# A change to a kernel

A Trainium2 kernel in raw Bass. Each change is traced through the code before it is run; then its result is given, and at the end why.

## The kernel

This version passes the check below. Parts that the changes do not touch are left out, as marked.

~~~python
from contextlib import ExitStack
import concourse.bass as bass
from concourse import mybir
P = 128
F32 = mybir.dt.float32
BF16 = mybir.dt.bfloat16
I32 = mybir.dt.int32
U32 = mybir.dt.uint32
U8 = mybir.dt.uint8
ALU = mybir.AluOpType
ACT = mybir.ActivationFunctionType
AX = mybir.AxisListType.X
EPS = 1e-5
# ... lines 14 to 20 stand in the diff
        sem = self.nc.alloc_semaphore(name=name)
        self.stage_sems.append(sem)
        return sem
# ... lines 24 to 28 left out
    def end_stage(self):
        clear(self, self.stage_sems + self.pool_dma_sems)
        for sem in self.stage_sems:
            self.nc.release_semaphore(sem)
        self.stage_sems = []
        self.pool_dma_used = 0
def rest(k, eng, sem, value):
    eng.wait_ge(sem, value)
def hold(k, eng, sem, value):
    eng.wait_ge(sem, value)
    eng.sem_inc(k.s_seen, 1)
def prime(k, eng, sems):
    for sem in sems:
        eng.dma_start(k.primed[k.n_primed:k.n_primed + 1], k.zero[0:1, 0:16]).then_inc(sem, 16)
        k.n_primed += 1
class Chain:
    def __init__(self, eng, sem, k=None, first=0, wait=rest):
        self.eng, self.sem, self.k, self.n, self.first, self.wait = eng, sem, k, 0, first, wait
    def __call__(self, ins):
        self.n += 1
        ins.then_inc(self.sem, 1)
        self.wait(self.k, self.eng, self.sem, self.first + self.n)
class LayerNorm:
    def __init__(self, k, sb):
        self.k = k
        self.s_step, self.s_var, self.s_std = (k.sem(n) for n in ("ln_step", "ln_var", "ln_std"))
        self.stats, self.mv, self.rstd = sb("ln_stats", [P, 6], F32), sb("ln_mv", [P, 2], F32), sb("ln_rstd", [P, 2], F32)
    def rows(self, v, t, x, out):
        k, rstd = self.k, self.rstd
        link = Chain(v, self.s_step, k, 3 * t, hold)
        link(v.bn_stats(self.stats[:], x))
        v.bn_aggr(self.mv[:], self.stats[:]).then_inc(self.s_var, 1)
        rest(k, v, self.s_std, t + 1)
        link(v.reciprocal(rstd[:, 1:2], rstd[:, 0:1]))
        link(v.tensor_scalar(out, x, self.mv[:, 0:1], rstd[:, 1:2], ALU.subtract, ALU.mult))
# ... lines 64 to 85 left out
def stage_edges(k, x, src, dst, etype):
    nc, NG = k.nc, k.NG
    H = NG // 2
# ... lines 89 to 91 left out
        k.sem(n) for n in ("e_fill", "e_ld", "e_cv", "e_tp", "e_ev", "e_dv", "e_pe", "e_pad"))
    with ExitStack() as st:
        sb = lambda n, s, d: st.enter_context(nc.sbuf_tensor(n, s, d))
# ... lines 95 to 100 left out
        t1 = sb("e_t1", [P, NG * PER], F32)
        t2 = sb("e_t2", [P, NG * PER], F32)
# ... lines 103 to 105 left out
        with nc.Block() as block:
            @block.gpsimd
            def _(pool):
                pool.memset(raw[:, 0], -1).then_inc(s_fill, 1)
                pool.memset(raw[:, 1:3], 0).then_inc(s_fill, 1)
                pool.memset(zpad[:], 0.0).then_inc(s_fill, 1)
            @block.sync
            def _(sp):
                sp.wait_ge(s_fill, 3)
                n = 0
                for a, v in enumerate((dst, src, etype)):
                    rows = v[0:full * EG].rearrange("(g e) -> g e", e=EG)
# ... lines 118 to 133 left out
                per = k.EX * k.CS * k.D // P // 8
                rows = k.buf[0:k.EX * k.CS].rearrange("(b p a) d -> b p (a d)", p=P, b=8)
# ... lines 136 to 200 left out
                def _(pool):
                    pool.iota(k.win_i[:], pattern=[[1, 1]], base=0, channel_multiplier=0).then_inc(k.s_win, 1)
                    pool.wait_ge(k.s_win, 1)
                @block.vector
                def _(v):
                    v.wait_ge(k.s_win, 1)
                    v.tensor_scalar(k.rel[:], k.dstf[:], k.win_f[:, 0:1], None, ALU.subtract).then_inc(k.s_win, 1)
                    v.wait_ge(k.s_win, 2)
                    v.tensor_scalar(k.win_f[:], k.win_f[:], float(WIN), None, ALU.add).then_inc(k.s_win, 1)
                    v.wait_ge(k.s_win, 3)
# ... lines 211 to 221 left out
def stage_degrees(k):
# ... lines 223 to 225 left out
    with ExitStack() as st:
        sb = lambda n, s, d: st.enter_context(nc.sbuf_tensor(n, s, d))
# ... lines 228 to 230 left out
        def run(fixed):
# ... lines 232 to 244 left out
                    def add(g, u):
                        at = (v.value_load(k.base[0:1, bass.ds(g, 1)], min_val=0, max_val=k.NP - WIN)
                              if fixed is None else fixed)
                        v.wait_ge(s_mm, g + 1)
                        v.wait_ge(s_add, g + 2)
                        v.tensor_tensor(k.degT[:, bass.ds(at, WIN)], k.degT[:, bass.ds(at, WIN)],
                                        ps[:, u, 0:WIN], ALU.add).then_inc(s_add, 1)
# ... lines 252 to 276 left out
            def _(v):
                link = Chain(v, k.sem("d_z"))
                link(v.memset(k.degT[:], 0.0))
                link(v.memset(k.win_f[:], 0.0))
# ... lines 281 to 285 left out
            def _(pe):
                for t in range(k.NT):
                    mm = pe.matmul(psr[:, t:t + 1], k.degT[:, t * P:(t + 1) * P], k.ones[0:k.R, 0:1],
                                   start=True, stop=True)
                mm.then_inc(s_row, 1)
            @block.scalar
            def _(act):
                act.wait_ge(s_c, 1)
                act.activation(k.dinv[:], k.dinv[:], ACT.Sqrt).then_inc(s_rt, 1)
            @block.vector
            def _(v):
                link = Chain(v, s_c)
                v.wait_ge(s_row, 1)
                link(v.tensor_scalar(k.dinv[:], psr[:, 0:k.NT], 1.0, None, ALU.add))
                v.wait_ge(s_rt, 1)
                link(v.reciprocal(k.dinv[:], k.dinv[:]))
                link(v.tensor_scalar(k.degT[:], k.degT[:], 1.0, None, ALU.max))
                link(v.reciprocal(k.degT[:], k.degT[:]))
def stage_relations(k, W_r, W0_w, W0_b):
    nc, D, R = k.nc, k.D, k.R
    NC = R * D // 512
    nm = ("r_w", "r_w0", "r_w0t", "r_w0c", "r_x0", "r_x1", "r_ln", "r_xn", "r_tp", "r_xt", "r_mm",
# ... lines 308 to 310 left out
    s_x, s_h, s_o = (s_x0, s_x1), (s_h0, s_h1), (s_o0, s_o1)
    with ExitStack() as st:
        sb = lambda n, s, d: st.enter_context(nc.sbuf_tensor(n, s, d))
        ps_ = lambda n, s: st.enter_context(nc.psum_tensor(n, s, F32))
# ... lines 315 to 328 left out
        with nc.Block() as block:
# ... lines 330 to 340 left out
            def _(v):
# ... lines 342 to 370 left out
                last = k.NT // 2 - 1
# ... lines 372 to 439 left out
    nc, D, NG = k.nc, k.D, k.NG
# ... lines 441 to 446 left out
        sb = lambda n, s, d: st.enter_context(nc.sbuf_tensor(name + n, s, d))
# ... lines 448 to 453 left out
        psw = st.enter_context(nc.psum_tensor(name + "psw", [P, 2, 512], F32))
# ... lines 455 to 509 left out
                    def add(g, u):
                        at = (v.value_load(k.base[0:1, bass.ds(g, 1)], min_val=0, max_val=k.NP - WIN)
                              if fixed is None else fixed)
                        v.wait_ge(s_mm, g + 3)
                        v.wait_ge(s_add, g + 2)
                        v.tensor_tensor(k.accT[:, :, bass.ds(at, WIN)], k.accT[:, :, bass.ds(at, WIN)],
                                        ps[:, u, :, 0:WIN], ALU.add).then_inc(s_add, 1)
# ... lines 517 to 572 left out
            def _(v):
                link = Chain(v, k.sem(name + "z"))
                link(v.memset(k.accT[:], 0.0))
                link(v.memset(k.win_f[:], 0.0))
        for_windows(k, name, run)
def stage_route(k, gate_w, gate_b):
    nc, D, NT, EX = k.nc, k.D, k.NT, k.EX
    (s_cs, s_cx, s_ld, s_x0, s_x1, s_tp, s_add, s_ln, s_xn, s_t2, s_xt, s_lg, s_lc, s_st, s_o0, s_o1, s_rt, s_ex, s_pe) = (
        (k.pool_dma_sem if n in ("o0", "o1") else k.sem)("g_" + n) for n in ("cs", "cx", "ld", "x0", "x1", "tp", "add", "ln", "xn", "t2", "xt", "lg", "lc", "st",
                                  "o0", "o1", "rt", "ex", "pe"))
    s_x, s_o = (s_x0, s_x1), (s_o0, s_o1)
    with ExitStack() as st:
        sb = lambda n, s, d=F32: st.enter_context(nc.sbuf_tensor("g_" + n, s, d))
        ps_ = lambda n, s: st.enter_context(nc.psum_tensor("g_" + n, s, F32))
# ... lines 587 to 591 left out
        xb = sb("xb", [P, 2, D])
# ... lines 593 to 595 left out
        lg = sb("lg", [P, NT, EX])
        psa = ps_("psa", [P, 2, 2, 256])
        pst = ps_("pst", [P, 2, 2, 256])
        psl = ps_("psl", [P, 2, 512])
        with nc.Block() as block:
            @block.sync
            def _(sp):
                sp.dma_start(gw[:], gate_w.rearrange("(k p) e -> p k e", p=P)).then_inc(s_ld, 16)
                sp.dma_start(gb[:], gate_b.partition_broadcast(P)).then_inc(s_ld, 16)
                with sp.Fori(0, NT // 2) as i:
                    for u in range(2):
                        rest(k, sp, s_add, 2 * i + u + 1)
                        sp.dma_start(xb[:, u], k.x1[bass.ds((2 * i + u) * P, P)]).then_inc(s_x[u], 16)
# ... lines 609 to 686 left out
        mx, me, se, pick, val = (sb(n, [P, NT]) for n in ("mx", "me", "se", "pick", "val"))
        e_, eq, oh, cum, tot = (sb(n, [P, NT, EX]) for n in ("e", "eq", "oh", "cum", "tot"))
# ... lines 689 to 695 left out
            def _(pool):
                pool.iota(tok_i[:], pattern=[[P, NT]], base=EX * k.CS, channel_multiplier=1).then_inc(s_st, 1)
                pool.wait_ge(s_st, 1)
                pool.tensor_copy(tok[:], tok_i[:]).then_inc(s_st, 1)
                pool.wait_ge(s_st, 2)
            @block.scalar
            def _(act):
                act.wait_ge(s_rt, 2)
                act.activation(e_[:], e_[:], ACT.Exp).then_inc(s_ex, 1)
            @block.tensor
            def _(pe):
                pe.wait_ge(s_rt, 9)
                pe.matmul(psl[:, 0, 0:N8], k.upper[:], oh[:].rearrange("p t e -> p (t e)"), start=True, stop=True)
                pe.matmul(psl[:, 1, 0:N8], k.ones[:], oh[:].rearrange("p t e -> p (t e)"),
                          start=True, stop=True).then_inc(s_pe, 1)
# ... lines 711 to 765 left out
def stage_experts(k, w1, b1, w2, b2):
    nc, D, EX, CS = k.nc, k.D, k.EX, k.CS
    F = w1.shape[2]
    FB, TB = F // P, CS // P
    nm = ("b", "bt", "bc", "w0", "w1", "v0", "v1", "x0", "x1", "c0", "c1", "tp", "tc", "h", "hc", "y", "yc", "sc")
    S = {n: (k.pool_dma_sem if n == "sc" else k.sem)("x_" + n) for n in nm}
    s_w, s_v, s_x, s_c = ((S[a + "0"], S[a + "1"]) for a in ("w", "v", "x", "c"))
    with ExitStack() as st:
        sb = lambda n, s, d=F32: st.enter_context(nc.sbuf_tensor("x_" + n, s, d))
        ps_ = lambda n, s: st.enter_context(nc.psum_tensor("x_" + n, s, F32))
# ... lines 776 to 779 left out
        xT = sb("xT", [P, 2, CS])
        hT = sb("hT", [P, FB, CS])
        ys = sb("ys", [P, TB, D])
        pst, psh, psy = ps_("pst", [P, 2, 512]), ps_("psh", [P, 4, 512]), ps_("psy", [P, 2, 512])
# ... lines 784 to 875 left out
def stage_combine(k, W):
    nc, D, NT = k.nc, k.D, k.NT
    nm = ("w", "x0", "x1", "i", "y0", "y1", "m", "g", "a", "ln", "xn", "tp", "xt", "mm", "ev", "o0", "o1", "q0", "q1")
    S = {n: (k.pool_dma_sem if n in ("y0", "y1", "o0", "o1", "q0", "q1") else k.sem)("c_" + n) for n in nm}
    s_x, s_y, s_o, s_q = ((S[a + "0"], S[a + "1"]) for a in ("x", "y", "o", "q"))
    with ExitStack() as st:
        sb = lambda n, s, d=F32: st.enter_context(nc.sbuf_tensor("c_" + n, s, d))
        ps_ = lambda n, s: st.enter_context(nc.psum_tensor("c_" + n, s, F32))
        w = sb("w", [P, 2, D])
        big, small, none = sb("big", [P, D]), sb("small", [P, D]), sb("none", [P, D])
        xb, yr, xo = sb("xb", [P, 2, D]), sb("yr", [P, 2, D]), sb("xo", [P, 2, D])
# ... lines 887 to 891 left out
        with nc.Block() as block:
            @block.sync
            def _(sp):
                sp.dma_start(w[:], W.rearrange("(k p) o -> p k o", p=P)).then_inc(S["w"], 16)
                with sp.Fori(0, NT // 2) as i:
                    for u in range(2):
                        t = 2 * i + u
                        rest(k, sp, S["a"], t + 1)
                        sp.dma_start(xb[:, u], k.x1[bass.ds(t * P, P)]).then_inc(s_x[u], 16)
            @block.gpsimd
            def _(pool):
# ... lines 903 to 927 left out
                last = NT // 2 - 1
# ... lines 929 to 973 left out
                pe.sem_inc(S["tp"], 2)
# ... lines 975 to 988 left out
def stage_x3(k, b):
    nc, D, NT = k.nc, k.D, k.NT
    nm = ("cs", "b", "x0", "x1", "z0", "z1", "tp", "a", "q", "ln", "xn", "t2", "xt", "o0", "o1")
    S = {n: (k.pool_dma_sem if n in ("o0", "o1") else k.sem)("n_" + n) for n in nm}
    s_x, s_z, s_o = ((S[a + "0"], S[a + "1"]) for a in ("x", "z", "o"))
    with ExitStack() as st:
        sb = lambda n, s, d=F32: st.enter_context(nc.sbuf_tensor("n_" + n, s, d))
        ps_ = lambda n, s: st.enter_context(nc.psum_tensor("n_" + n, s, F32))
        bs = sb("bs", [P, D])
        xb, gb, xo, xn = (sb(n, [P, 2, D]) for n in ("xb", "gb", "xo", "xn"))
# ... lines 999 to 1003 left out
        with nc.Block() as block:
# ... lines 1005 to 1024 left out
            def _(pe):
                pe.sem_inc(S["t2"], 2)
                def sums(i, u):
                    t = 2 * i + u
                    rest(k, pe, S["cs"], t + 1)
                    rest(k, pe, S["a"], t + 1)
                    for kk in range(2):
                        mm = pe.transpose(psa[:, u, kk * P:(kk + 1) * P], stg[:, u, kk], k.ident[:])
                    mm.then_inc(S["tp"], 1)
# ... lines 1034 to 1071 left out
            def _(v):
                v.sem_inc(S["a"], 2)
                v.wait_ge(S["b"], 16)
                with v.Fori(0, NT // 2) as i:
                    for u in range(2):
# ... lines 1077 to 1080 left out
                        link = Chain(v, S["q"], k, t * Q)
                        link(v.tensor_tensor(z[:], psa[:, u, 0:D], gb[:, u], ALU.add))
                        link(v.scalar_tensor_tensor(out=z[:], in0=z[:], scalar=k.dinv[:, bass.ds(t, 1)], in1=bs[:],
                                                    op0=ALU.mult, op1=ALU.add))
                        link(v.scalar_tensor_tensor(out=z2[:], in0=z[:], scalar=0.2, in1=z[:],
                                                    op0=ALU.mult, op1=ALU.max))
                        rest(k, v, s_o[u], 16 * (i + 1))
                        link(v.tensor_tensor(xo[:, u], xb[:, u], z2[:], ALU.add))
                        v.sem_inc(S["a"], 1)
# ... lines 1090 to 1096 stand in the diff
    S = {n: k.sem("i_" + n) for n in nm}
    s_o = (S["o0"], S["o1"])
    with ExitStack() as st:
        sb = lambda n, s, d=F32: st.enter_context(nc.sbuf_tensor("i_" + n, s, d))
        ps_ = lambda n, s: st.enter_context(nc.psum_tensor("i_" + n, s, F32))
        wr = sb("wr", [P, 8, 2 * P])
        wT = sb("wT", [P, 2, 8, P])
        br = sb("br", [16, P])
# ... lines 1105 to 1111 stand in the diff
                sp.dma_start(wr[:], W_ih.rearrange("(g p) d -> p g d", p=P)).then_inc(S["w"], 16)
                sp.dma_start(br[0:8], b_ih.rearrange("(g p) -> g p", p=P)).then_inc(S["w"], 16)
                sp.dma_start(br[8:16], b_hh.rearrange("(g p) -> g p", p=P)).then_inc(S["w"], 16)
                prime(k, sp, s_o)
                with sp.Fori(0, L // 2) as i:
                    for u in range(2):
                        s = 2 * i + u
                        rest(k, sp, S["ea"], 4 * s + 8)
                        rest(k, sp, S["ed"], 4 * s + 8)
                        sp.dma_start(k.xp[bass.ds(s, 1)].rearrange("o p g c -> p (o g) c"), xs[:, u]).then_inc(s_o[u], 16)
                for s in s_o:
                    sp.wait_ge(s, 16 * (L // 2 + 1))
            @block.tensor
            def _(pe):
                pe.wait_ge(S["w"], 48)
                for n in range(8):
                    if n >= 2:
                        pe.wait_ge(S["wc"], n - 1)
                    for kk in range(2):
                        mm = pe.transpose(psw[:, n % 2, kk * P:(kk + 1) * P], wr[:, GATES[n], kk * P:(kk + 1) * P], k.ident[:])
                    mm.then_inc(S["wt"], 1)
                pe.wait_ge(S["wc"], 8)
                pe.transpose(psw[:, 0, 0:16], br[:], k.ident[0:16, 0:16]).then_inc(S["wt"], 1)
# ... lines 1135 to 1146 left out
            def _(act):
                act.wait_ge(S["bs"], 8)
                act.sem_inc(S["ea"], 4)
                with act.Fori(0, L // 2) as i:
                    for u in range(2):
                        s = 2 * i + u
                        rest(k, act, s_o[u], 16 * (i + 1))
                        for n in range(0, 8, 2):
                            rest(k, act, S["mm"], 8 * s + n + 1)
                            act.activation(xs[:, u, n], psm[:, n % 4, 0:C], ACT.Identity, bias=bsum[:, n:n + 1]
                                           ).then_inc(S["ea"], 1)
            @block.vector
            def _(v):
                for n in range(8):
                    v.wait_ge(S["wt"], n + 1)
                    v.tensor_copy(wT[:, :, n], psw[:, n % 2, 0:2 * P].rearrange("p (k t) -> p k t", k=2)).then_inc(S["wc"], 1)
                v.wait_ge(S["wt"], 9)
                v.tensor_copy(wr[:, 0, 0:8], psw[:, 0, 0:8]).then_inc(S["b"], 1)
                v.wait_ge(S["b"], 1)
                for n in range(8):
                    g = GATES[n]
                    v.tensor_tensor(bsum[:, n:n + 1], psw[:, 0, 8 + g:9 + g], wr[:, 0, g:g + 1], ALU.add).then_inc(S["bs"], 1)
                v.wait_ge(S["bs"], 8)
                v.sem_inc(S["ed"], 4)
                with v.Fori(0, L // 2) as i:
                    for u in range(2):
                        s = 2 * i + u
                        rest(k, v, s_o[u], 16 * (i + 1))
                        for n in range(1, 8, 2):
                            rest(k, v, S["mm"], 8 * s + n + 1)
                            v.tensor_scalar(xs[:, u, n], psm[:, n % 4, 0:C], bsum[:, n:n + 1], None, ALU.add
# ... lines 1178 to 1184 stand in the diff
    s_x = (S["x0"], S["x1"])
    sb = lambda n, s, d=F32: st.enter_context(nc.sbuf_tensor("l_" + n, s, d))
    ps_ = lambda n, s: st.enter_context(nc.psum_tensor("l_" + n, s, F32))
    k.hall = sb("hall", [P, L + 1, 2, C])
    with ExitStack() as st:
        wr = sb("wr", [P, 8, 2 * P])
        wT = sb("wT", [P, 2, 8, P])
# ... lines 1192 to 1198 stand in the diff
        tc = [sb(f"tc{x}", [P, 2, H]) for x in range(2)]
        moved = sb("moved", [P, 2, 2, C - 1])
        oks = sb("oks", [P, 2])
# ... lines 1202 to 1209 stand in the diff
                sp.dma_start(wr[:], W_hh.rearrange("(g p) d -> p g d", p=P)).then_inc(S["w"], 16)
            @block.tensor
            def _(pe):
                pe.wait_ge(S["w"], 16)
                for n in range(8):
                    if n >= 2:
                        pe.wait_ge(S["wc"], n - 1)
                    for kk in range(2):
                        mm = pe.transpose(psw[:, n % 2, kk * P:(kk + 1) * P], wr[:, GATES[n], kk * P:(kk + 1) * P], k.ident[:])
                    mm.then_inc(S["wt"], 1)
            @block.vector
            def _(v):
                link = Chain(v, S["z"])
                for n in range(8):
                    v.wait_ge(S["wt"], n + 1)
                    v.tensor_copy(wT[:, :, n], psw[:, n % 2, 0:2 * P].rearrange("p (k t) -> p k t", k=2)).then_inc(S["wc"], 1)
                link(v.memset(k.hall[:, 0], 0.0))
                link(v.memset(cell[:], 0.0))
                link(v.memset(cell0[:], 0.0))
        sems = [S[n] for n in nm[3:] if n != "z"]
        def sweep():
            with nc.Block() as block:
                @block.sync
                def _(sp):
# ... lines 1234 to 1311 stand in the diff
                def _(v):
                    link = Chain(v, S["q"])
                    link(v.tensor_tensor(moved[:, 0], k.hall[:, L, :, 0:C - 1], k.hall[:, 0, :, 1:C], ALU.subtract))
                    link(v.tensor_tensor(moved[:, 1], cell[:, :, 0:C - 1], cell0[:, :, 1:C], ALU.subtract))
                    link(v.tensor_tensor(moved[:], moved[:], moved[:], ALU.mult))
                    link(v.tensor_scalar(moved[:], moved[:], TOL * TOL, None, ALU.is_le))
                    link(v.tensor_reduce(oks[:, 0:1], moved[:].rearrange("p a k c -> p (a k c)"), AX, ALU.add))
                    v.wait_ge(S["pe"], 1)
                    link(v.tensor_scalar(okf[:], psk[0:1, 0:1], TOTAL - 0.5, None, ALU.is_lt))
                    link(v.tensor_copy(flag[:], okf[:]))
                    link(v.tensor_copy(cell0[:, :, 1:C], cell[:, :, 0:C - 1]))
                    link(v.tensor_copy(k.hnext[:], k.hall[:, L, :, 0:C - 1]))
                @block.tensor
                def _(pe):
                    pe.wait_ge(S["q"], 5)
                    pe.matmul(psk[0:1, 0:1], oks[:, 0:1], k.ones[:, 0:1], start=True, stop=True).then_inc(S["pe"], 1)
            clear(k, sems)
        def next_pass():
            with nc.Block() as block:
                @block.vector
                def _(v):
                    link = Chain(v, S["q"])
                    link(v.tensor_copy(k.hall[:, 0, :, 1:C], k.hnext[:]))
                    link(v.tensor_copy(cell[:], cell0[:]))
            clear(k, (S["q"],))
            sweep()
        sweep()
        with nc.Fori(0, FAST_PASSES - 1):
            next_pass()
        moving = lambda: nc.values_load(flag[0:1, 0:1], min_val=0, max_val=1) > 0
        with nc.If(moving()):
            with nc.Fori(0, C - FAST_PASSES):
                with nc.If(moving()):
                    next_pass()
# ... lines 1346 to 1355 stand in the diff
        sb = lambda n, s, d=F32: st.enter_context(nc.sbuf_tensor("o_" + n, s, d))
# ... lines 1357 to 1384 stand in the diff
                sp.dma_start(wl[:], W_lin).then_inc(S["ld"], 16)
                sp.dma_start(bl[:], b_lin.partition_broadcast(P)).then_inc(S["ld"], 16)
                sp.dma_start(fwb[:], fw.rearrange("a d -> (a d)").partition_broadcast(P)).then_inc(S["ld"], 16)
                sp.dma_start(bwb[:], bw.rearrange("a d -> (a d)").partition_broadcast(P)).then_inc(S["ld"], 16)
            @block.tensor
# ... lines 1390 to 1506 stand in the diff
                     L1_ffn_bw_att, out):
    k = K()
    k.nc = nc
    k.N, k.D = x.shape
    k.E = src.shape[0]
    k.R = L0_gnn_W_r.shape[0]
    k.EX = L0_ffn_gate_w.shape[1]
    k.NT = -(-k.N // P)
    k.NT += k.NT % 2
    k.NP = k.NT * P
    k.NG = -(-k.E // EG)
# ... lines 1518 to 1525 stand in the diff
        dram = lambda n, s, d=F32: nc.dram_tensor("scratch_" + n, s, d, **k_kinds.get(n, {})).ap()
        k.s_seen, k.s_win = (ctx.enter_context(nc.semaphore(n)) for n in ("seen", "win"))
        k.xpad, k.x1, k.x2, k.x3, k.gtab = (dram(n, (k.NP, k.D)) for n in ("xpad", "x1", "x2", "x3", "gtab"))
        k.primed, k.n_primed = dram("primed", (64, 16)), 0
        k.typ = dram("typ", (k.NG * EG,), I32)
        k.hrel = dram("hrel", (k.NP, k.R * k.D))
        k.buf = dram("buf", (k.EX * k.CS + k.NP, k.D))
# ... lines 1533 to 1535 left out
        k.iota, k.part = sb("iota", [P, P]), sb("part", [P, 1])
        k.ones, k.zero, k.ident, k.upper, k.strict = (sb(n, [P, P]) for n in ("ones", "zero", "ident", "upper", "strict"))
        k.dinv, k.gate = sb("dinv", [P, k.NT]), sb("gate", [P, k.NT])
# ... lines 1539 to 1605 left out
~~~

## The check

Each version is built for the chip and then run in the instruction-level simulator with its race detector on. The run must end, and the outputs must be finite and agree with the reference within bounds. A version can fail by a data race, a semaphore race, a deadlock, NaN or inf, wrong values, a read of memory that it has not written, or a refusal by the build. The simulator fills memory that was never written with NaN and refuses most reads of bytes that still belong to an earlier tile.

## Change 1, to the kernel above

~~~diff
--- before.py
+++ after.py
@@ -14,7 +14,7 @@
 WIN = 128
 PER = 4
 EG = PER * P
-FAST_PASSES = 3
+FAST_PASSES = 4
 TOL = 2.0 ** -20
 class K:
     def sem(self, name):
@@ -1090,7 +1090,7 @@
                         rest(k, v, S["t2"], t + 1)
                         ln.rows(v, t, xo[:, u], xn[:, u])
                         v.sem_inc(S["xn"], 1)
-GATES = (0, 1, 2, 3, 6, 7, 4, 5)
+GATES = (0, 1, 2, 3, 4, 5, 6, 7)
 def stage_inputs(k, W_ih, b_ih, b_hh):
     nc, C, L = k.nc, k.C, k.L
     nm = ("w", "b", "wt", "wc", "mm", "ea", "ed", "o0", "o1", "bs")
@@ -1105,7 +1105,7 @@
         bsum = sb("bsum", [P, 8])
         xs = sb("xs", [P, 2, 8, C])
         psw, psm = ps_("psw", [P, 2, 512]), ps_("psm", [P, 4, 512])
-        xT = k.accT[:, :, 0:k.N].rearrange("p k (c s) -> p k s c", s=L)
+        xT = k.accT[:].rearrange("p k (c s) -> p k s c", s=L)
         with nc.Block() as block:
             @block.sync
             def _(sp):
@@ -1178,7 +1178,7 @@
                                             ).then_inc(S["ed"], 1)
 def stage_lstm(k, st, W_hh):
     nc, C, L = k.nc, k.C, k.L
-    halves = ((0, (C + 1) // 2), ((C + 1) // 2, C))
+    halves = ((0, C // 2), (C // 2, C))
     nm = ("w", "wt", "wc", "x0", "x1", "z", "mm0", "mm1", "ga0", "ga1", "sg0", "sg1", "cc0", "cc1", "tc0", "tc1",
           "h0", "h1", "d0", "d1", "e", "q", "pe")
     S = {n: k.sem("l_" + n) for n in nm}
@@ -1192,7 +1192,7 @@
         cell = sb("cell", [P, 2, C])
         cell0 = sb("cell0", [P, 2, C])
         xq = sb("xq", [P, 2, 8, C])
-        H = halves[0][1]
+        H = C // 2
         gate = [sb(f"gate{x}", [P, 8, H]) for x in range(2)]
         tig = [sb(f"tig{x}", [P, 2, H]) for x in range(2)]
         tfc = [sb(f"tfc{x}", [P, 2, H]) for x in range(2)]
@@ -1202,8 +1202,9 @@
         okf = sb("okf", [1, 1])
         flag = sb("flag", [1, 1], I32)
         psw = ps_("psw", [P, 2, 512])
-        psg = [ps_(f"psg{x}", [P, 8, 64]) for x in range(2)]
-        psk = ps_("psk", [P, 512])
+        psg = [ps_(f"psg{x}", [P, 12, P]) for x in range(2)]
+        bank = lambda n: n if n < 6 else n + 2
+        psk = psw[:, 0]
         with nc.Block() as block:
             @block.sync
             def _(sp):
@@ -1234,78 +1235,72 @@
                     with sp.Fori(0, L // 2) as i:
                         for u in range(2):
                             s = 2 * i + u
-                            rest(k, sp, S["ga0"], s + 1)
-                            rest(k, sp, S["ga1"], s + 1)
+                            rest(k, sp, S["h0"], s + 1)
+                            rest(k, sp, S["h1"], s + 1)
                             sp.dma_start(xq[:, u], k.xp[bass.ds(s, 1)].rearrange("o p g c -> p (o g) c")
                                          ).then_inc(s_x[u], 16)
                 @block.tensor
                 def _(pe):
                     with pe.Fori(0, L) as s:
                         for x, (a, b) in enumerate(halves):
-                            rest(k, pe, S[f"h{x}"], s + 1)
-                            rest(k, pe, S[f"ga{x}"], s + 2)
+                            rest(k, pe, S[f"ga{x}"], 2 * s + 2)
+                            rest(k, pe, S[f"h{x}"], s + 2)
                             for n in range(8):
                                 for kk in range(2):
-                                    mm = pe.matmul(psg[x][:, n, 0:b - a], wT[:, kk, n],
+                                    mm = pe.matmul(psg[x][:, bank(n), 0:b - a], wT[:, kk, n],
                                                    k.hall[:, bass.ds(s, 1), kk, a:b].rearrange("p o c -> p (o c)"),
                                                    start=(kk == 0), stop=(kk == 1))
-                            mm.then_inc(S[f"mm{x}"], 1)
+                                if n in (5, 7):
+                                    mm.then_inc(S[f"mm{x}"], 1)
                 @block.vector
                 def _(v):
                     v.sem_inc(S["ga0"], 2)
                     v.sem_inc(S["ga1"], 2)
-                    v.sem_inc(S["h0"], 1)
-                    v.sem_inc(S["h1"], 1)
+                    v.sem_inc(S["h0"], 2)
+                    v.sem_inc(S["h1"], 2)
                     def add(i, u, x):
                         s, (a, b) = 2 * i + u, halves[x]
                         rest(k, v, s_x[u], 16 * (i + 1))
-                        rest(k, v, S[f"h{x}"], s + 1)
-                        rest(k, v, S[f"mm{x}"], s + 1)
-                        v.tensor_tensor(gate[x][:, :, 0:b - a], psg[x][:, :, 0:b - a], xq[:, u, :, a:b], ALU.add
-                                        ).then_inc(S[f"ga{x}"], 1)
+                        rest(k, v, S[f"h{x}"], s + 2)
+                        for n, (c, d) in enumerate(((0, 6), (6, 8))):
+                            rest(k, v, S[f"mm{x}"], 2 * s + n + 1)
+                            v.tensor_tensor(gate[x][:, c:d], psg[x][:, bank(c):bank(c) + d - c, 0:b - a], xq[:, u, c:d, a:b], ALU.add
+                                            ).then_inc(S[f"ga{x}"], 1)
                     def cells(i, u, x):
                         s, (a, b) = 2 * i + u, halves[x]
-                        n = b - a
-                        rest(k, v, S[f"sg{x}"], 2 * s + 2)
-                        v.tensor_tensor(tfc[x][:, :, 0:n], gate[x][:, 2:4, 0:n], cell[:, :, a:b], ALU.mult)
-                        v.tensor_tensor(tig[x][:, :, 0:n], gate[x][:, 0:2, 0:n], gate[x][:, 6:8, 0:n], ALU.mult
+                        rest(k, v, S[f"sg{x}"], 3 * s + 1)
+                        v.tensor_tensor(tfc[x][:], gate[x][:, 2:4], cell[:, :, a:b], ALU.mult)
+                        rest(k, v, S[f"sg{x}"], 3 * s + 2)
+                        v.tensor_tensor(tig[x][:], gate[x][:, 0:2], gate[x][:, 4:6], ALU.mult
                                         ).then_inc(S[f"d{x}"], 1)
                         rest(k, v, S[f"d{x}"], s + 1)
-                        v.tensor_tensor(cell[:, :, a:b], tfc[x][:, :, 0:n], tig[x][:, :, 0:n], ALU.add
-                                        ).then_inc(S[f"cc{x}"], 1)
+                        v.tensor_tensor(cell[:, :, a:b], tfc[x][:], tig[x][:], ALU.add).then_inc(S[f"cc{x}"], 1)
                     def state(i, u, x):
                         s, (a, b) = 2 * i + u, halves[x]
+                        rest(k, v, S[f"sg{x}"], 3 * s + 3)
                         rest(k, v, S[f"tc{x}"], s + 1)
                         v.tensor_tensor(k.hall[:, bass.ds(s + 1, 1), :, a:b].rearrange("p o k c -> p (o k) c"),
-                                        gate[x][:, 4:6, 0:b - a], tc[x][:, :, 0:b - a], ALU.mult
-                                        ).then_inc(S[f"h{x}"], 1)
+                                        gate[x][:, 6:8], tc[x][:], ALU.mult).then_inc(S[f"h{x}"], 1)
                     with v.Fori(0, L // 2) as i:
                         for u in range(2):
-                            add(i, u, 0)
-                            cells(i, u, 0)
-                            add(i, u, 1)
-                            state(i, u, 0)
-                            cells(i, u, 1)
-                            state(i, u, 1)
+                            for x in range(2):
+                                add(i, u, x)
+                                cells(i, u, x)
+                                state(i, u, x)
                 @block.scalar
                 def _(act):
                     act.activation(tc[0][:, 0, 0:1], k.zero[:, 0:1], ACT.Sigmoid)
                     act.activation(tc[0][:, 0, 1:2], k.zero[:, 0:1], ACT.Tanh).then_inc(S["e"], 1)
                     act.wait_ge(S["e"], 1)
-                    def gates(s, x):
-                        n = halves[x][1] - halves[x][0]
-                        rest(k, act, S[f"ga{x}"], s + 3)
-                        act.activation(gate[x][:, 0:6, 0:n], gate[x][:, 0:6, 0:n], ACT.Sigmoid).then_inc(S[f"sg{x}"], 1)
-                        act.activation(gate[x][:, 6:8, 0:n], gate[x][:, 6:8, 0:n], ACT.Tanh).then_inc(S[f"sg{x}"], 1)
-                    def cells(s, x):
-                        a, b = halves[x]
-                        rest(k, act, S[f"cc{x}"], s + 1)
-                        act.activation(tc[x][:, :, 0:b - a], cell[:, :, a:b], ACT.Tanh).then_inc(S[f"tc{x}"], 1)
                     with act.Fori(0, L) as s:
-                        gates(s, 0)
-                        cells(s, 0)
-                        gates(s, 1)
-                        cells(s, 1)
+                        for x, (a, b) in enumerate(halves):
+                            rest(k, act, S[f"ga{x}"], 2 * s + 3)
+                            act.activation(gate[x][:, 0:4], gate[x][:, 0:4], ACT.Sigmoid).then_inc(S[f"sg{x}"], 1)
+                            act.activation(gate[x][:, 4:6], gate[x][:, 4:6], ACT.Tanh).then_inc(S[f"sg{x}"], 1)
+                            rest(k, act, S[f"ga{x}"], 2 * s + 4)
+                            act.activation(gate[x][:, 6:8], gate[x][:, 6:8], ACT.Sigmoid).then_inc(S[f"sg{x}"], 1)
+                            rest(k, act, S[f"cc{x}"], s + 1)
+                            act.activation(tc[x][:], cell[:, :, a:b], ACT.Tanh).then_inc(S[f"tc{x}"], 1)
             TOTAL = float(2 * 2 * (C - 1) * P)
             with nc.Block() as block:
                 @block.vector
@@ -1346,10 +1341,14 @@
                 nc.all_engine_barrier()
         nc.all_engine_barrier()
 def stage_output(k, W_lin, b_lin, fw, bw, out):
-    nc, D, C, L = k.nc, k.D, k.C, k.L
-    T = 2 * L
-    NO = (C + 1) // 2
-    nm = ("ha", "hb", "ld", "wt", "wc", "tp", "lg", "a", "s", "tot", "totc", "x0", "x1", "t2", "w", "pf", "q", "o0", "o1", "sm")
+    nc, D, C, L, NT = k.nc, k.D, k.C, k.L, k.NT
+    CT = P // L
+    NO = -(-k.N // P)
+    last = k.N - (NO - 1) * P
+    assert NO % 2 == 1 and NO >= NT - 1
+    n_pick = 4 + (NO < NT)
+    nm = ("ld", "wt", "wc", "hs", "tp", "ea", "ed", "g", "w", "run", "tot", "tc", "x0", "x1", "a", "pf", "q", "f",
+          "o0", "o1")
     S = {n: (k.pool_dma_sem if n in ("o0", "o1") else k.sem)("o_" + n) for n in nm}
     s_x, s_o = (S["x0"], S["x1"]), (S["o0"], S["o1"])
     with ExitStack() as st:
@@ -1357,28 +1356,15 @@
         ps_ = lambda n, s: st.enter_context(nc.psum_tensor("o_" + n, s, F32))
         wl, wlT = sb("wl", [2, D]), sb("wlT", [P, 2, 2])
         bl, fwb, bwb = sb("bl", [P, 2]), sb("fwb", [P, D]), sb("bwb", [P, D])
-        lt = sb("lt", [P, 2])
-        pickg = sb("pickg", [P, NO])
-        run = sb("run", [P, D])
-        totb = sb("totb", [P, D])
-        w = sb("w_", [P, 2, D])
-        xb, ob = sb("xb", [P, 2, D]), sb("ob", [P, 2, D])
-        t1, t2 = sb("t1", [P, D]), sb("t2_", [P, D])
-        hs = sb("hs", [P, 2, 2, T])
-        psh, psl, psp, pss = ps_("psh", [P, 2, 512]), ps_("psl", [P, 2, 512]), ps_("psp", [P, 2, 512]), ps_("pss", [P, 512])
-        A, B = 4, 8
-        def copies(act, sem, used, per):
-            def tile(m, n, u):
-                hold(k, act, used, per * (m + 1))
-                for kk in range(2):
-                    ins = act.copy(hs[:, u, kk, 0:n * L].rearrange("p (c s) -> p c s", s=L),
-                                   k.hall[:, 1:L + 1, kk, :].rearrange("p s c -> p c s")[:, bass.ds(2 * m, n), :])
-                ins.then_inc(sem, 1)
-            act.sem_inc(used, 2 * per)
-            with act.Fori(0, NO // 2) as i:
-                for u in range(2):
-                    tile(2 * i + u, 2, u)
-            tile(NO - 1, 1, 0)
+        lt, pick = sb("lt", [P, NT, 2]), sb("pick", [P, NT])
+        hs = sb("hs", [P, 2, 2, P])
+        hrow, w = sb("hrow", [P, NT, D]), sb("w_", [P, NT, D])
+        run, totb = sb("run", [P, 2, D]), sb("totb", [P, D])
+        xb, ob, a1 = sb("xb", [P, 2, D]), sb("ob", [P, 2, D]), sb("a1", [P, D])
+        t1, t2 = sb("t1", [P, 2, D]), sb("t2_", [P, 2, D])
+        psh, psl, psp, pss = ps_("psh", [P, 2, 512]), ps_("psl", [P, NT, 2]), ps_("psp", [P, 2, 512]), ps_("pss", [P, 512])
+        psw = ps_("psw", [P, 512])
+        row = lambda a, t: a[:, bass.ds(t, 1), :].rearrange("p o d -> p (o d)")
         with nc.Block() as block:
             @block.sync
             def _(sp):
@@ -1390,117 +1376,151 @@
             def _(pe):
                 pe.wait_ge(S["ld"], 64)
                 for kk in range(2):
-                    mm = pe.transpose(psl[:, 0, kk * 2:kk * 2 + 2], wl[:, kk * P:(kk + 1) * P], k.ident[0:2, 0:2])
+                    mm = pe.transpose(psw[:, kk * 2:kk * 2 + 2], wl[:, kk * P:(kk + 1) * P], k.ident[0:2, 0:2])
                 mm.then_inc(S["wt"], 1)
                 pe.wait_ge(S["wc"], 1)
-                def tile(m, n, u):
-                    rest(k, pe, S["ha"], m + 1)
-                    rest(k, pe, S["s"], m + 1)
-                    for kk in range(2):
-                        mm = pe.transpose(psh[0:n * L, u, kk * P:(kk + 1) * P], hs[:, u, kk, 0:n * L], k.ident[:])
-                    for kk in range(2):
-                        mm = pe.matmul(psl[0:n * L, u, 0:2], hs[:, u, kk, 0:n * L], wlT[:, kk], start=(kk == 0), stop=(kk == 1))
-                    mm.then_inc(S["lg"], 1)
-                with pe.Fori(0, NO // 2) as i:
-                    for u in range(2):
-                        tile(2 * i + u, 2, u)
-                tile(NO - 1, 1, 0)
-                pe.wait_ge(S["s"], NO + 2)
-                pe.matmul(pss[:, 0:D], k.ones[:], run[:], start=True, stop=True).then_inc(S["tot"], 1)
+                pe.sem_inc(S["tp"], 2)
+                with pe.Fori(0, NT // 2) as i:
+                    for u in range(2):
+                        t = 2 * i + u
+                        rest(k, pe, S["hs"], t + 1)
+                        rest(k, pe, S["ea"], t + 1)
+                        for kk in range(2):
+                            pe.transpose(psh[:, u, kk * P:(kk + 1) * P], hs[:, u, kk], k.ident[:])
+                        for kk in range(2):
+                            mm = pe.matmul(psl[:, bass.ds(t, 1), :].rearrange("p o l -> p (o l)"), hs[:, u, kk],
+                                           wlT[:, kk], start=(kk == 0), stop=(kk == 1))
+                        mm.then_inc(S["tp"], 1)
             @block.scalar
             def _(act):
-                copies(act, S["ha"], S["lg"], 1)
+                with act.Fori(0, NT // 2) as i:
+                    for u in range(2):
+                        t = 2 * i + u
+                        hold(k, act, S["tp"], t + 1)
+                        act.copy(hs[:, u].rearrange("p k (c s) -> p k c s", s=L),
+                                 k.hall[:, 1:L + 1].rearrange("p s k c -> p k c s")[:, :, bass.ds(t * CT, CT), :]
+                                 ).then_inc(S["hs"], 1)
             @block.vector
             def _(v):
                 v.wait_ge(S["wt"], 1)
-                v.tensor_copy(wlT[:].rearrange("p k l -> p (k l)"), psl[:, 0, 0:4]).then_inc(S["wc"], 1)
-                link = Chain(v, S["sm"])
+                v.tensor_copy(wlT[:].rearrange("p k l -> p (k l)"), psw[:, 0:4]).then_inc(S["wc"], 1)
+                v.sem_inc(S["ea"], 2)
+                with v.Fori(0, NT // 2) as i:
+                    for u in range(2):
+                        t = 2 * i + u
+                        hold(k, v, S["tp"], t + 3)
+                        v.tensor_copy(row(hrow, t), psh[:, u, 0:D]).then_inc(S["ea"], 1)
+                link = Chain(v, S["g"])
+                link(v.tensor_tensor(lt[:], psl[:], bl[:].rearrange("p (o l) -> p o l", o=1)
+                                     .broadcast_to([P, NT, 2]), ALU.add))
+                link(v.tensor_tensor(pick[:].rearrange("p (t o) -> p t o", o=1), lt[:, :, 1:2], lt[:, :, 0:1],
+                                     ALU.is_gt))
+                link(v.tensor_copy(a1[:, 0:1], k.part[:, 0:1]))
+                link(v.tensor_scalar(a1[:, 0:1], a1[:, 0:1], float(last), None, ALU.is_lt))
+                link(v.tensor_tensor(pick[:, NO - 1:NO], pick[:, NO - 1:NO], a1[:, 0:1], ALU.mult))
+                if NO < NT:
+                    link(v.memset(pick[:, NO:NT], 0.0))
+        over = lambda a, n, m: a[:, n:m].rearrange("p (t o) -> p t o", o=1).broadcast_to([P, m - n, D])
+        cut = NT * 2 // 3
+        with nc.Block() as block:
+            @block.vector
+            def _(v):
+                link = Chain(v, S["w"])
+                link(v.tensor_tensor(w[:, 0:cut], hrow[:, 0:cut], over(pick, 0, cut), ALU.mult))
+                link(v.tensor_tensor(fwb[:], fwb[:], bwb[:], ALU.subtract))
                 link(v.memset(run[:], 0.0))
-                v.sem_inc(S["s"], 2)
-                def tile(m, n, u):
-                    r = n * L
-                    rest(k, v, S["lg"], m + 3)
-                    link = Chain(v, S["a"], k, m * A)
-                    link(v.tensor_tensor(lt[0:r], psl[0:r, u, 0:2], bl[0:r], ALU.add))
-                    g = pickg[0:r, bass.ds(m, 1)]
-                    link(v.tensor_tensor(g, lt[0:r, 1:2], lt[0:r, 0:1], ALU.is_gt))
-                    link(v.tensor_scalar(t1[0:r], psh[0:r, u, 0:D], g, None, ALU.mult))
-                    link(v.tensor_tensor(run[0:r], run[0:r], t1[0:r], ALU.add))
-                    v.sem_inc(S["s"], 1)
-                with v.Fori(0, NO // 2) as i:
-                    for u in range(2):
-                        tile(2 * i + u, 2, u)
-                tile(NO - 1, 1, 0)
-                v.wait_ge(S["tot"], 1)
-                v.tensor_tensor(totb[:], pss[:, 0:D], bwb[:], ALU.mult).then_inc(S["totc"], 1)
-                v.tensor_tensor(fwb[:], fwb[:], bwb[:], ALU.subtract).then_inc(S["totc"], 1)
-                v.memset(run[:], 0.0).then_inc(S["totc"], 1)
-                v.wait_ge(S["totc"], 3)
+                v.wait_ge(S["q"], 1)
+                link(v.tensor_tensor(totb[:], pss[:, 0:D], t1[:, 0], ALU.add))
+                link(v.tensor_tensor(totb[:], totb[:], bwb[:], ALU.mult))
+            @block.gpsimd
+            def _(pool):
+                pool.tensor_tensor(w[:, cut:NT], hrow[:, cut:NT], over(pick, cut, NT), ALU.mult).then_inc(S["a"], 1)
+            @block.tensor
+            def _(pe):
+                pe.wait_ge(S["w"], 1)
+                pe.wait_ge(S["a"], 1)
+                for t in range(0, NT, 2):
+                    mm = pe.matmul(pss[:, 0:2 * D], k.ones[:], w[:, t:t + 2].rearrange("p t d -> p (t d)"),
+                                   start=(t == 0), stop=(t == NT - 2))
+                mm.then_inc(S["f"], 1)
+            @block.scalar
+            def _(act):
+                act.wait_ge(S["f"], 1)
+                act.copy(t1[:, 0], pss[:, D:2 * D]).then_inc(S["q"], 1)
+        nc.gpsimd.sem_clear(S["a"])
+        nc.all_engine_barrier()
+        E_ = 3
         with nc.Block() as block:
             @block.sync
             def _(sp):
-                def tile(m, n, u, j):
-                    rest(k, sp, S["q"], B * m + 1)
-                    sp.dma_start(xb[0:n * L, u], k.x3[bass.ds(m * T, n * L)]).then_inc(s_x[u], 16)
+                def load(t, u, r):
+                    rest(k, sp, S["ed"], t + 1)
+                    sp.dma_start(xb[0:r, u], k.x3[bass.ds(t * P, r)]).then_inc(s_x[u], 16)
                 with sp.Fori(0, NO // 2) as i:
                     for u in range(2):
-                        tile(2 * i + u, 2, u, i)
-                tile(NO - 1, 1, 0, NO // 2)
+                        load(2 * i + u, u, P)
+                load(NO - 1, 0, last)
             @block.gpsimd
             def _(pool):
                 prime(k, pool, s_o)
-                def tile(m, n, u):
-                    hold(k, pool, S["q"], B * (m + 1) + 1)
-                    pool.dma_start(out[bass.ds(m * T, n * L)], ob[0:n * L, u]).then_inc(s_o[u], 16)
-                with pool.Fori(0, NO // 2) as i:
-                    for u in range(2):
-                        tile(2 * i + u, 2, u)
-                tile(NO - 1, 1, 0)
+                def part(i, t, u, r):
+                    hold(k, pool, s_x[u], 16 * (i + 1))
+                    hold(k, pool, S["ed"], t + 1)
+                    link = Chain(pool, S["a"], k, E_ * t, hold)
+                    link(pool.tensor_tensor(a1[0:r], row(w, t)[0:r], bwb[0:r], ALU.mult))
+                    link(pool.tensor_tensor(t1[0:r, u], xb[0:r, u], totb[0:r], ALU.add))
+                    link(pool.tensor_tensor(t1[0:r, u], t1[0:r, u], a1[0:r], ALU.subtract))
+                def store(t, u, r):
+                    hold(k, pool, S["ed"], t + 3)
+                    pool.dma_start(out[bass.ds(t * P, r)], ob[0:r, u]).then_inc(s_o[u], 16)
+                part(0, 0, 0, P)
+                with pool.Fori(0, NO // 2 - 1) as i:
+                    part(i, 2 * i + 1, 1, P)
+                    store(2 * i, 0, P)
+                    part(i + 1, 2 * i + 2, 0, P)
+                    store(2 * i + 1, 1, P)
+                part(NO // 2 - 1, NO - 2, 1, P)
+                store(NO - 3, 0, P)
+                part(NO // 2, NO - 1, 0, last)
+                store(NO - 2, 1, P)
+                store(NO - 1, 0, last)
                 pool.wait_ge(s_o[0], 16 * (NO // 2 + 2))
                 pool.wait_ge(s_o[1], 16 * (NO // 2 + 1))
             @block.tensor
             def _(pe):
-                def tile(m, n, u):
-                    r = n * L
-                    rest(k, pe, S["hb"], m + 1)
-                    rest(k, pe, S["q"], B * m + 1)
-                    for kk in range(2):
-                        mm = pe.transpose(psh[0:r, u, kk * P:(kk + 1) * P], hs[:, u, kk, 0:r], k.ident[:])
-                    mm.then_inc(S["t2"], 1)
-                    rest(k, pe, S["w"], m + 1)
-                    pe.matmul(psp[0:r, u, 0:D], k.ones[:, 0:r], run[:], start=True, stop=False)
-                    pe.matmul(psp[0:r, u, 0:D], k.strict[0:r, 0:r], w[0:r, u], start=False, stop=True).then_inc(S["pf"], 1)
+                def before(t, u, r):
+                    rest(k, pe, S["run"], t + 1)
+                    rest(k, pe, S["ed"], t + 1)
+                    pe.matmul(psp[0:r, u, 0:D], k.ones[:, 0:r], run[:, u], start=True, stop=False)
+                    pe.matmul(psp[0:r, u, 0:D], k.strict[:, 0:r], row(w, t), start=False, stop=True).then_inc(S["pf"], 1)
                 with pe.Fori(0, NO // 2) as i:
                     for u in range(2):
-                        tile(2 * i + u, 2, u)
-                tile(NO - 1, 1, 0)
-            @block.scalar
-            def _(act):
-                copies(act, S["hb"], S["t2"], 1)
+                        before(2 * i + u, u, P)
+                before(NO - 1, 0, last)
             @block.vector
             def _(v):
-                v.sem_inc(S["q"], 1)
-                def tile(m, n, u, i):
-                    r = n * L
-                    link = Chain(v, S["q"], k, m * B + 1)
-                    rest(k, v, S["t2"], m + 3)
-                    link(v.tensor_scalar(w[0:r, u], psh[0:r, u, 0:D], pickg[0:r, bass.ds(m, 1)], None, ALU.mult))
-                    v.sem_inc(S["w"], 1)
-                    rest(k, v, s_x[u], 16 * (i + 1))
+                v.sem_inc(S["ed"], 2)
+                v.sem_inc(S["pf"], 1)
+                v.sem_inc(S["run"], 1)
+                def sums(t, u):
+                    rest(k, v, S["pf"], t + 1)
+                    rest(k, v, S["run"], t + 1)
+                    v.tensor_tensor(run[:, 1 - u], run[:, u], row(w, t), ALU.add).then_inc(S["run"], 1)
+                def rows(i, t, u, r):
+                    rest(k, v, S["a"], E_ * (t + 1))
+                    v.scalar_tensor_tensor(out=t2[0:r, u], in0=row(hrow, t)[0:r], scalar=2.0, in1=t1[0:r, u],
+                                           op0=ALU.mult, op1=ALU.add).then_inc(S["g"], 1)
+                    rest(k, v, S["pf"], t + 2)
+                    v.tensor_tensor(ob[0:r, u], psp[0:r, u, 0:D], fwb[0:r], ALU.mult).then_inc(S["g"], 1)
                     rest(k, v, s_o[u], 16 * (i + 1))
-                    link(v.scalar_tensor_tensor(out=t1[0:r], in0=psh[0:r, u, 0:D], scalar=2.0, in1=xb[0:r, u],
-                                                op0=ALU.mult, op1=ALU.add))
-                    link(v.tensor_tensor(t2[0:r], w[0:r, u], bwb[0:r], ALU.mult))
-                    link(v.tensor_tensor(t1[0:r], t1[0:r], t2[0:r], ALU.subtract))
-                    link(v.tensor_tensor(t1[0:r], t1[0:r], totb[0:r], ALU.add))
-                    rest(k, v, S["pf"], m + 1)
-                    link(v.tensor_tensor(t2[0:r], psp[0:r, u, 0:D], fwb[0:r], ALU.mult))
-                    link(v.tensor_tensor(run[0:r], run[0:r], w[0:r, u], ALU.add))
-                    link(v.tensor_tensor(ob[0:r, u], t1[0:r], t2[0:r], ALU.add))
+                    rest(k, v, S["g"], n_pick + 2 * (t + 1))
+                    v.tensor_tensor(ob[0:r, u], ob[0:r, u], t2[0:r, u], ALU.add).then_inc(S["ed"], 1)
+                v.wait_ge(S["g"], n_pick)
                 with v.Fori(0, NO // 2) as i:
                     for u in range(2):
-                        tile(2 * i + u, 2, u, i)
-                tile(NO - 1, 1, 0, NO // 2)
+                        sums(2 * i + u, u)
+                        rows(i, 2 * i + u, u, P)
+                rows(NO // 2, NO - 1, 0, last)
 def gnn_moe_gcn_lstm(nc, x, src, dst, edge_type_16, L0_gnn_W_r, L0_gnn_W0_w, L0_gnn_W0_b, L0_ffn_gate_w,
                      L0_ffn_gate_b, L0_ffn_w1, L0_ffn_b1, L0_ffn_w2, L0_ffn_b2, L1_gnn_W, L1_gnn_b, L1_ffn_W_ih,
                      L1_ffn_W_hh, L1_ffn_b_ih, L1_ffn_b_hh, L1_ffn_W_lin, L1_ffn_b_lin, L1_ffn_fw_att,
@@ -1518,8 +1538,9 @@
     assert k.NG % 2 == 0 and k.D == 2 * P
     k.CAP = -(-5 * k.N // (4 * k.EX))
     k.CS = -(-k.CAP // 512) * 512
-    k.C, k.L = 125, k.N // 125
-    assert k.C * k.L == k.N and k.L % 2 == 0
+    k.L = 32
+    k.C = k.NP // k.L
+    assert k.C % 2 == 0 and k.C // 2 <= P and P % k.L == 0
     with ExitStack() as ctx:
         k.stage_sems, k.pool_dma_sems, k.pool_dma_used = [], [], 0
         sb = lambda n, s, d=F32: ctx.enter_context(nc.sbuf_tensor("k_" + n, s, d))
~~~

### Trace

1. Hunks in the diff's order.
- `FAST_PASSES` goes from 3 to 4.
- `GATES` becomes the identity, so slots are i, i, f, f, g, g, o, o.
- `stage_inputs` views all of `k.accT`.
- `stage_lstm`: `halves` and `H` use `C // 2`; `psg` becomes `[P, 12, P]` with `bank(n)`; `psk` becomes `psw[:, 0]`. The step loop changes its counts on `ga`, `h`, `mm` and `sg`.
- `stage_output` is rewritten with `hrow`, `w`, `pick`, `run[:, 2]`, `t1`, `t2` and `ob`. It also has new PSUM tensors, a middle block that uses Pool, a clear of `S["a"]`, and counters `g`, `ed`, `run`, `pf` and `a`.
- The main function sets `L = 32` and `C = NP / 32`.

2. Sizes. N is not printed. The asserts want `NO % 2 == 1`, and NT is even, so `NO = NT - 1` and `NO < NT` is true. N = 6000 gives NT 48, NO 47, `last` 112, C 192 and halves of 96. An N such as 4000 (NO 32) would trip the assert. The old `k.C * k.L == k.N` admits both. The 128-column slots of `psg` suit a half above 64, which agrees with the larger N.

3. Gate order. The cell uses `gate[:, 2:4]` as f, `0:2` as i, `4:6` as g under Tanh, and `6:8` as o. `bsum` and both weight transposes go through `GATES`. The order is consistent.

4. PSUM in the LSTM. `psg` is 12 * 512 B = 6 KiB, three banks, twice. With `psw` at two banks that makes eight. `stage_experts` also takes 2 + 4 + 2 banks, so no bank is held persistently. Slots 0-5 lie in banks 0-1, and `bank(6)` = 8 lies in bank 2. Vector reads slots 0-5 after `mm` reaches 2s+1 while PE writes slots 8-9. The banks differ, so there is no collision. `psk` reuses `psw` only after the block that reads it has ended.

5. LSTM counts. `ga` starts at 2 and gains 2 per step; `h` starts at 2 and gains 1.
- s = 0: PE waits `ga` 2 and `h` 2, both from the seeds. ACT waits `ga` 3, then 4. Vector waits `sg` 1, 2, 3 and `tc` 1.
- s = 10: PE waits `ga` 22 (adds of step 9 done) and `h` 12 (state of step 9 done).
- s = 31: PE waits 64 and 33, and the same relations hold.
- `sp` waits `h` >= s+1, which is the state of step s-2, the last user of `xq[:, u]`.

In the step loop `tc[x]` is rewritten only after `ga` 2s+3. That add follows `rest(h, s + 2)`, so the earlier read is over. `cell` is rewritten after Vector waited on `tc`. Nothing is open here.

6. Padding. `accT` spans NP columns, as `max_val=k.NP - WIN` shows, and stage x3 loops over all NT tiles. The exact writes are in left-out lines. Padded rows come last in the sequence, and `pick` masks them.

7. Output, first block. `tp` starts at 2, and ACT waits t+1 before refilling `hs[:, u]`, which means tile t-2 is done. Vector waits t+3 before reading `psh`. `psl` is read only after the last `tp`. The second block orders `w` through `S["w"]` and `S["a"]`. `pss[:, 0:2 * D]` is 512 fp32, one bank. `totb` follows `q`. The clear of `S["a"]` stands between blocks and before a barrier.

8. Is `n_pick` the true count of `g`? The links are the `lt` add (1), `is_gt` (2), `tensor_copy` into `a1` (3), `is_lt` (4), the mask multiply (5) and the `memset` under `if NO < NT` (6). The code says `n_pick = 4 + (NO < NT)` = 5. The real value entering the last block is 6.

9. What does the shift do in `rows`? At t = 0 the `t2` write raises `g` to 7 and the multiply into `ob` raises it to 8. The wait is `rest(k, v, S["g"], n_pick + 2 * (t + 1))` = 7. It is met by the `t2` increment alone. The next instruction is `v.tensor_tensor(ob[0:r, u], ob[0:r, u], t2[0:r, u], ALU.add)`, which reads the `ob` that the multiply may still be writing. At t = 20 the multiply raises `g` to 48 and the wait is 47; at t = 46 they are 100 and 99. No other wait covers it: `s_o[u]` counts stores, and `pf` precedes the multiply. The Trainium skill's VectorE page says that the DRAIN does not make a same-engine read-after-write safe without a semaphore. This is an unordered RAW on `ob` at every tile.

10. Does the write of `ob` wait for the older store? The lines in order are `rest(pf)`, then `v.tensor_tensor(ob[0:r, u], psp[0:r, u, 0:D], fwb[0:r], ALU.mult)`, and only then `rest(k, v, s_o[u], 16 * (i + 1))`. For t = 2, u = 0, the store of tile 0 was issued by Pool after `ed` 3. The multiply of tile 2 waits for `a` >= 9 and `pf` >= 4.

Could `a` carry the order? Pool runs `part(0)`, `part(1)`, `store(0)`, `part(2)`. So `a` = 9 shows that `store(0)` was issued, not that its DMA has read `ob[:, 0]`. In the Trainium skill's DMA page only the full semaphore shows completion, and that wait comes after the write. This is a WAR between the store's read and Vector's multiply. At t = 0 nothing is in flight; from t = 2 on every tile has it.

11. Other counters of the last block. `ed` starts at 2. `sp` and Pool wait t+1, and stores wait t+3, the sum of tile t. `run` starts at 1, `sums(t)` waits t+1, and PE waits the same. `pf` starts at 1, and `sums(t)` waits t+1, the matmul of tile t-1, before overwriting `run[:, 1 - u]`. Pool's chain on `a` reaches 3(t+1), as `rows` expects. Every wait can be met, so no deadlock appears.

12. Space. `hrow` and `w` are 48 KiB each at N = 6000, and `hall` is 33 * 2 * 192 * 4 = 50,688 B. What persists is in left-out lines, so no total can be formed. A larger N would be tighter, and a refusal stays possible.

13. Weighing. Two unordered accesses to `ob` were found. The RAW from the off-by-one `n_pick` is present from tile 0. The WAR against the output DMA is present from tile 2. Neither depends on hidden lines. A build refusal, by the odd-`NO` assert or by space, would come earlier but rests on an unprinted size. The forecast is a data race on `ob` in the last block of `stage_output`.

Verdict before the run: it fails with a data race (chance of passing: 6 in 100).

### Result

The version failed with a data race.

~~~text
RaceCondition: Single-core race (core 0)
READ(o_ob) without proper synchronization with prior op WRITE(o_ob) which is DVE instruction #6755, but this READ is only synchronized with DVE instructions through #6754.
Prior Instruction I-7753 : DVE TensorTensor wait:S[o_pf]>=R[DVE_tmp_7750] out=[dt.float32@o_ob_set:[[512, 128], [1, 256]]] in=[dt.float32@o_psp_set:[[1024, 128], [1, 256]], dt.float32@o_fwb_set:[[256, 128], [1, 256]]] op=AluOpType.mult  update:S[o_g]++1
Current Instruction I-7764 : DVE TensorTensor wait:S[o_g]>=R[DVE_tmp_7761] out=[dt.float32@o_ob_set:[[512, 128], [1, 256]]] in=[dt.float32@o_ob_set:[[512, 128], [1, 256]], dt.float32@o_t2__set:[[512, 128], [1, 256]]] op=AluOpType.add  update:S[o_ed]++1
~~~

## Trying a fix

Step 9 found this fault. The message's write I-7753 is the `psp` times `fwb` multiply and its read I-7764 the final add, on `o_ob`. `n_pick` must count all six links. Step 10's late `s_o[u]` wait is mended too, by placing it before the multiply.

~~~diff
--- before.py
+++ after.py
@@ -1347,5 +1347,5 @@
     last = k.N - (NO - 1) * P
     assert NO % 2 == 1 and NO >= NT - 1
-    n_pick = 4 + (NO < NT)
+    n_pick = 5 + (NO < NT)
     nm = ("ld", "wt", "wc", "hs", "tp", "ea", "ed", "g", "w", "run", "tot", "tc", "x0", "x1", "a", "pf", "q", "f",
           "o0", "o1")
@@ -1512,6 +1512,6 @@
                                            op0=ALU.mult, op1=ALU.add).then_inc(S["g"], 1)
                     rest(k, v, S["pf"], t + 2)
+                    rest(k, v, s_o[u], 16 * (i + 1))
                     v.tensor_tensor(ob[0:r, u], psp[0:r, u, 0:D], fwb[0:r], ALU.mult).then_inc(S["g"], 1)
-                    rest(k, v, s_o[u], 16 * (i + 1))
                     rest(k, v, S["g"], n_pick + 2 * (t + 1))
                     v.tensor_tensor(ob[0:r, u], ob[0:r, u], t2[0:r, u], ALU.add).then_inc(S["ed"], 1)
~~~

At t = 0 the add now waits for `g` 8, which only the multiply supplies; at t = 46 it waits for 100. The multiply of tile t waits until the store of tile t-2 has landed. That store is issued before `part(t)`, so the earlier wait closes no cycle. No space changes. The remaining risk is a fault in the last block, or wrong values, that the stop at the first tile hid. Chance of passing: 86 in 100.

The patched version passed the check.

The run confirms that both edits together pass; neither was run alone, and the patched version was not run on a chip. The patch cures both faults: the `g` wait now covers the multiply, and the `s_o[u]` wait covers the store's read. The multiply gives up its overlap with the older store of the same slot. The `s_o[u]` wait could also stand at the head of `rows`.

## Why change 1 failed

The deciding rule is that a wait or an explicit drain must cover a same-engine read-after-write on Vector. The simulator's race detector enforces it, and the Trainium skill's VectorE page gives the semaphore for the chip. Its measured stale cases are a `[P,1]` statistic and the tail of a tile. A chip is thus exposed, but stale values for this 256-column pair are not run.

The second fault falls under the DMA rule: that a store was issued does not show that it has finished with its source; its full completion count does, so here the wait must precede the first new write there.

Before the change, `link`, a `Chain` on `S["q"]`, waited after each operation for a count of its own. The single write of `ob` came after `rest(k, v, s_o[u], 16 * (i + 1))`.

The trace in hindsight. The forecast was right. Steps 8 and 9 decided it and hold, with their counts at t = 20 and t = 46. Step 10's second fault, the write of `ob` ahead of the `s_o[u]` wait, was real by the code, though the message does not name it. The patched version lacks it, since the wait now precedes the multiply. The result settles the doubt of steps 2, 12 and 13: the build accepted the odd-`NO` assert and the space. Step 6 leaned on left-out lines, and step 2's N = 6000 was a guess.

To carry over. When later waits start from a hand-written count of a chain's increments, recount every link, conditional ones included, and compare each wait with the value after the producer it must cover. When a write moves into a buffer that a DMA reads, check that the DMA's completion wait stands before the first write.
